# A change to a kernel

A Trainium2 kernel in raw Bass. Each change is traced through the code before it is run; then its result is given, and at the end why.

## The inputs

From the reference program:

~~~python
kernel_name = 'mk_conv_attn_hybrid_d2_conv_nchw768_r4_f5f95c'
~~~

The reference program's inputs, by name, type and shape:

~~~text
x: float32 [8, 192, 16, 16]
L0_conv_conv_w: float32 [192, 220]
L0_conv_conv_b: float32 [192]
L1_attn_wq: float32 [192, 192]
L1_attn_wk: float32 [192, 192]
L1_attn_wv: float32 [192, 192]
L1_ffn_Wg: float32 [8, 192]
L1_ffn_bg: float32 [8]
L1_ffn_W1: float32 [8, 469, 192]
L1_ffn_W2: float32 [8, 469, 192]
L1_ffn_W3: float32 [8, 192, 469]
~~~

## The kernel

This version passes the check below. Parts that the changes do not touch are left out, as marked.

~~~python
from contextlib import ExitStack
import concourse.bass as bass
from concourse import mybir
F32 = mybir.dt.float32
F32R = mybir.dt.float32r
BF16 = mybir.dt.bfloat16
I32 = mybir.dt.int32
U32 = mybir.dt.uint32
ALU = mybir.AluOpType
ACT = mybir.ActivationFunctionType
AX_X = mybir.AxisListType.X
P = 128
IMAGES = 8
SIDE = 16
PIX = SIDE * SIDE
C = 192
CA, CB = P, C - P
HALVES = PIX // P
TILES = IMAGES * HALVES
GROUPS = 32
KERNEL = 7
REACH = KERNEL // 2
NEAR = P + 4 * SIDE
EDGE = REACH * SIDE + REACH
REACHED = 2 * EDGE + 1
TAPS = REACHED + 1
GROW = NEAR + EDGE
SHEAR = GROW + 1
HALF_SPAN = P * SHEAR
IMAGE_SPAN = HALVES * HALF_SPAN
SKEW = P - (PIX - NEAR) - EDGE
LAG = 3
QUARTER = TILES // 4
GANGS = ((0, 2), (2, 5), (5, 8))
EXPERTS = 8
F = 469
FE = F + 1
FT = 4
W12 = 2 * FE
W3C = FT * C
STAGE = 2 * W12 + W3C
WALL = 3 * W12 + 2 * W3C
SLOTS = TILES + EXPERTS - 1
PAD = P
REGION = TILES * P + PAD
EMPTY = EXPERTS * REGION
NO_TOKEN = 1 << 20
ROW = C + 4
EPS_NORM = 1e-12
EPS = 1e-5
NEG = -1e30
SM_SCALE = float(C) ** -0.5
AHEAD = 2
# ... lines 54 to 60 left out
_at = 0
for _n, _w in (("id", P), ("mask", 3 * P), ("wg", 2 * EXPERTS), ("bg", 2 * EXPERTS), ("desc", 2 * EXPERTS), ("base", EXPERTS), ("slot", SLOTS + 1), ("tri", 2 * P)):
    S2[_n] = (_at, _at + _w)
    _at += _w
S2N = _at
def build(nc, x_cm, x_tm, small1, small2, w_all, out):
    xs = nc.dram_tensor("token_rows", (EMPTY + P, ROW), F32).ap()
    near = nc.dram_tensor("near_rows", (IMAGES * IMAGE_SPAN + HALF_SPAN,), F32).ap()
    top = ExitStack()
    with top:
        def sb(name, shape, dt=F32, ctx=top):
            return ctx.enter_context(nc.sbuf_tensor(name, shape, dt))
        def sem(name):
            return top.enter_context(nc.semaphore(name))
        bank = [top.enter_context(nc.psum_tensor(f"bank{i}", [P, 512], F32)) for i in range(8)]
# ... lines 76 to 84 left out
        run = sb("run", [P, EXPERTS])
        posi = sb("posi", [P, TILES], I32)
        def c2(name):
            return s2[:, S2[name][0]:S2[name][1]]
        ident = c2("id")
        early = ExitStack()
        early.enter_context(nc.sbuf_tensor("early_gap", [P, WALL], F32R))
# ... lines 92 to 111 left out
        gnb = sb("gnb", [P, IMAGES, 2], ctx=early)
        ssq = sb("ssq", [P, TILES], ctx=early)
        rn = sb("rn", [P, TILES], ctx=early)
        root = sb("root", [P, TILES], ctx=early)
        emptyt = sb("emptyt", [P, ROW], ctx=early)
        early.close()
        middle = ExitStack()
        middle.enter_context(nc.sbuf_tensor("middle_gap", [P, (EXPERTS - 1) * WALL], F32R))
        xn = sb("xn", [P, HALVES, 2 * CA], ctx=middle)
        XH = sb("XH", [P, 2, 2, PIX], F32R, middle)
        XL = sb("XL", [P, 2, 2, PIX], F32R, middle)
        UH = sb("UH", [P, 2, 2, PIX], F32R, middle)
        uAl = sb("uAl", [P, 2, PIX], F32R, middle)
        V = sb("V", [P, 2, HALVES, C], ctx=middle)
        sc_sb = sb("scores_sb", [P, 3 * P], ctx=middle)
        Pr = sb("probs", [P, 3 * P], ctx=middle)
        PT = sb("probs_t", [P, 3 * P], ctx=middle)
        xn2 = sb("xn2", [P, HALVES, C], ctx=middle)
        x2T = sb("x2T", [P, 2, PIX], ctx=middle)
        tstat = sb("tstat", [P, TILES, 6], ctx=middle)
        ln1 = sb("ln1", [P, TILES, 2], ctx=middle)
        ln2 = sb("ln2", [P, HALVES, 2], ctx=middle)
        lnv = sb("lnv", [P, HALVES], ctx=middle)
        rs0 = sb("rs0", [P, HALVES], ctx=middle)
        newt = sb("newt", [P, 2, TILES], ctx=middle)
        logs = sb("logs", [P, TILES], ctx=middle)
        guess = sb("guess", [P, TILES], ctx=middle)
        smx = sb("smx", [P, 2], ctx=middle)
        rsum = sb("rsum", [P, 2], ctx=middle)
        nmx = sb("nmx", [P, 2], ctx=middle)
        ssum = sb("ssum", [P, 2], ctx=middle)
        lg = sb("lg", [P, 2, EXPERTS], ctx=middle)
        gmx = sb("gmx", [P, 2], ctx=middle)
        oh = sb("oh", [P, 2, EXPERTS], BF16, middle)
        pos = sb("pos", [P, 2], ctx=middle)
        middle.close()
        wall = sb("wall", [P, EXPERTS, WALL], F32R)
        xf = sb("xf", [P, 2 * CA])
        FH = sb("FH", [P, 2, 2, P], F32R)
        FL = sb("FL", [P, 2, 2, P], F32R)
        gh = sb("gh", [P, 2, FT * P])
        HH = sb("HH", [P, 2, FT, P], F32R)
        HL = sb("HL", [P, 2, FT, P], F32R)
        yo = sb("yo", [P, 2, C])
        tiles_i = sb("tiles_i", [P, EXPERTS], I32)
        tiles_f = sb("tiles_f", [P, EXPERTS])
        ends = sb("ends", [P, 2, EXPERTS])
        started = sb("started", [P, SLOTS, EXPERTS])
        picked = sb("picked", [P, SLOTS, EXPERTS])
        per_slot = sb("per_slot", [P, 3, SLOTS])
        slot_expert = sb("slot_expert", [P, SLOTS], I32)
        slot_row = sb("slot_row", [P, SLOTS], I32)
        def on(t, k):
            return not isinstance(t, int) or 0 <= t - k < IMAGES
        def c1(name):
            return s1[:, S1[name][0]:S1[name][1]]
# ... lines 168 to 180 left out
        filled, empty_ready = sem("filled"), sem("empty_ready")
        (xn_ready, xt_ready, xh_ready, xl_ready, u_ready, uh_ready, ul_ready, v_ready, v_copied, s_ready, max_ready,
         exp_ready, pt_ready, pt_copied, o_ready, t2_ready, xn2_ready, t2t_ready, x2_copied, g_ready, oh_ready, pf_ready,
         pos_ready, var_ready, rs_ready, ln_ready, ln1_ready, o_taken, dve2, wall_hi, wall_lo) = (sem(n) for n in (
             "xn_ready", "xt_ready", "xh_ready", "xl_ready", "u_ready", "uh_ready", "ul_ready", "v_ready", "v_copied",
             "s_ready", "max_ready", "exp_ready", "pt_ready", "pt_copied", "o_ready", "t2_ready", "xn2_ready", "t2t_ready",
             "x2_copied", "g_ready", "oh_ready", "pf_ready", "pos_ready", "var_ready", "rs_ready", "ln_ready", "ln1_ready", "o_taken", "dve2", "wall_hi", "wall_lo"))
        group_in, attn_in, attn_split = sem("group_in"), sem("attn_in"), sem("attn_split")
        ln1_var, ln1_log, ln1_guess = sem("ln1_var"), sem("ln1_log"), sem("ln1_guess")
# ... lines 190 to 198 left out
        def _(sp):
            def load_images(g):
                a, z = GANGS[g]
                sp.dma_start(xcm[:, a:z].rearrange("p b t x -> p b (t x)"), x_cm[a:z].rearrange("b p x -> p b x")).then_inc(cm_in[g], 16)
# ... lines 203 to 208 left out
            load_images(2)
            sp.dma_start(rows[:, 0:TILES, 0:C], x_tm).then_inc(tm_in, 16)
            sp.dma_start(s1[:, attn0:S1N], small1[:, attn0:S1N]).then_inc(attn_in, 16)
            sp.wait_ge(empty_ready, 1)
            for e in range(EXPERTS + 1):
                sp.dma_start(xs[REGION * e:REGION * e + P, :], emptyt[:]).then_inc(empty_out, 16)
            def weights_in(e):
                sp.dma_start(stage[:, e % 2], w_all[e]).then_inc(stage_in[e % 2], 16)
# ... lines 217 to 228 left out
            for e in range(2, EXPERTS):
                sp.wait_ge(wall_lo, e - 1)
                sp.wait_ge(wall_q, e - 1)
                weights_in(e)
            sp.wait_ge(scattered, 16 * TILES)
            sp.wait_ge(empty_out, 16 * (EXPERTS + 1))
            sp.wait_ge(table_ready, 1)
            def load_slot(j, par, k):
                if k is not None:
                    sp.wait_ge(slot_in[par], 16 * k)
                sp.wait_ge(table_ready, 1)
                off = sp.value_load(slot_row[0:1, bass.ds(j, 1)], min_val=0, max_val=EMPTY)
                sp.dma_start(rows[:, bass.ds(j, 1), :].rearrange("p a c -> p (a c)"), xs[bass.ds(off, P), :]).then_inc(slot_in[par], 16)
            for j in range(2):
                load_slot(j, j, None)
            with sp.Fori(1, SLOTS // 2) as i:
                for par in range(2):
# ... lines 246 to 250 left out
        def _(pool):
# ... lines 252 to 254 left out
            nc.gpsimd.memset(taps[:].rearrange("p b h c -> p (b h c)"), 1.0).then_inc(filled, 1)
            pool.wait_ge(filled, 2)
            nc.gpsimd.iota(emptyt[:, C + 2:C + 3].bitcast(I32), pattern=[[0, 1]], base=NO_TOKEN, channel_multiplier=0).then_inc(empty_ready, 1)
            nc.gpsimd.iota(rows[:, 0:TILES, C + 2].bitcast(I32), pattern=[[P, TILES]], base=0, channel_multiplier=1).then_inc(filled, 1)
            nc.gpsimd.memset(rows[:, 0:TILES, C + 3], 0.0).then_inc(filled, 1)
            def group_root(g):
                a, z = GANGS[g]
                pool.wait_ge(gvar_ready, g + 1)
                nc.gpsimd.tensor_tensor(grs[:, a:z].rearrange("p b t -> p (b t)"), gvar[:, a:z].rearrange("p b t -> p (b t)"), root[:, 2 * a:2 * z], ALU.pow).then_inc(gstd_ready, 1)
            def pixel_root(b):
                pool.wait_ge(ssq_taken, b + 1)
                at = slice(HALVES * b, HALVES * (b + 1))
                nc.gpsimd.tensor_tensor(rn[:, at], ssq[:, at], root[:, at], ALU.pow).then_inc(rn_ready, 1)
            group_root(0)
            for b in range(IMAGES):
                pixel_root(b)
                if b in (0, 2):
                    group_root(1 + b // 2)
            pool.wait_ge(conv_taken, IMAGES)
            pool.wait_ge(empty_out, 16 * (EXPERTS + 1))
            def scatter_tokens(b):
                pool.wait_ge(pos_ready, b + 1 + AHEAD)
                for h in range(HALVES):
                    j = 2 * b + h
                    pool.indirect_dma_start(out=xs, out_offset=bass.IndirectOffsetOnAxis(ap=posi[:, j:j + 1].bitcast(U32), axis=0),
                                            in_=rows[:, j], in_offset=None,
                                            bounds_check=EMPTY - 1, oob_is_err=False).then_inc(scattered, 16)
            def weights_lo(e, par):
                pool.wait_ge(wall_hi, e + 1)
                pool.wait_ge(tm_in, 16)
                w = wall[:, e]
                nc.gpsimd.tensor_tensor(w[:, W12:2 * W12], stage[:, par, 0:W12], w[:, 0:W12].bitcast(F32), ALU.subtract)
                w3 = w[:, 3 * W12:WALL].rearrange("p (k s c) -> p k s c", s=2, c=C)
                nc.gpsimd.tensor_tensor(w3[:, :, 1], stage[:, par, 2 * W12:STAGE].rearrange("p (k c) -> p k c", c=C),
                                        w3[:, :, 0].bitcast(F32), ALU.subtract).then_inc(wall_lo, 1)
            for t in range(1, IMAGES + 3):
                if t < EXPERTS:
                    weights_lo(t - 1, 1 - t % 2)
                if t >= 3:
                    scatter_tokens(t - 3)
            weights_lo(EXPERTS - 1, (EXPERTS - 1) % 2)
            pool.sem_inc(yo_free, AHEAD)
            def send_slot(j, par):
                if j:
                    pool.wait_ge(out_sent[1 - par], 16 * ((j + 1) // 2))
                    pool.sem_inc(yo_free, 1)
                pool.wait_ge(y_taken, j + 1 + AHEAD)
                pool.wait_ge(tm_in, 16)
                pool.indirect_dma_start(out=out, out_offset=bass.IndirectOffsetOnAxis(ap=rows[:, j, C + 2:C + 3].bitcast(U32), axis=0),
                                        in_=yo[:, par], in_offset=None, bounds_check=TILES * P - 1, oob_is_err=False).then_inc(out_sent[par], 16)
            for j in range(SLOTS):
                send_slot(j, j % 2)
        @block.scalar
        def _(sc):
            sc.preload_act_table_set("natural_log_exp_and_others")
            def norm_pixels(b):
                if b >= 2:
                    sc.wait_ge(fl_ready, b - 1)
                    sc.wait_ge(sq_ready, b - 1)
                for t in range(2):
                    ins = nc.scalar.activation(f32t[:, b % 2, t], xcm[:, b, t], ACT.Identity, scale=grs[:, b, t:t + 1], bias=gnb[:, b, t:t + 1])
                ins.then_inc(f_ready, 1)
            def squares(b):
                sc.wait_ge(f_ready, b + 1)
                if b >= 2:
                    sc.wait_ge(ssq_ready, b - 1)
                nc.scalar.activation(sq[:, b % 2], f32t[:, b % 2], ACT.Square).then_inc(sq_ready, 1)
            def high_pixels(b):
                if b > LAG:
                    sc.wait_ge(conv_ready, b - LAG)
                if b >= 2:
                    sc.wait_ge(gram_ready, b - 1)
                nc.scalar.activation(f2[:, b % (LAG + 1), :, 0], f32t[:, b % 2], ACT.Copy).then_inc(fh_ready, 1)
            def copy_norms(b):
                sc.wait_ge(rnb_ready, b + 1)
                if b >= 2:
                    sc.wait_ge(gram_taken, b - 1)
                nc.scalar.activation(rnb[:, b % 2], bank[4][:, 0:PIX], ACT.Copy).then_inc(rnb_copied, 1)
            def copy_taps(b):
                sc.wait_ge(taps_t_ready, b + 1)
                if b >= 2:
                    sc.wait_ge(conv_ready, b - 1)
                nc.scalar.activation(tapsT[:, b % 2], bank[6][0:TAPS, 0:PIX], ACT.Copy).then_inc(taps_copied, 1)
# ... lines 338 to 359 left out
            sc.wait_ge(empty_out, 16 * (EXPERTS + 1))
            for s in (xn_ready, rs_ready, xh_ready, exp_ready, x2_copied, uh_ready, pt_copied, v_copied):
                sc.sem_inc(s, AHEAD)
            def weights_hi(part, e, par, loaded):
                if part == 0:
                    sc.wait_ge(conv_taken, IMAGES)
                    sc.wait_ge(stage_in[par], 16 * loaded)
                    sc.sem_inc(held, 1)
                w = wall[:, bass.ds(e, 1), :].rearrange("p a c -> p (a c)")
                if part == 0:
                    nc.scalar.activation(w[:, 0:W12], stage[:, par, 0:W12], ACT.Copy)
                elif part == 1:
                    nc.scalar.activation(w[:, 2 * W12:3 * W12], stage[:, par, W12:2 * W12], ACT.Copy)
                else:
                    w3 = w[:, 3 * W12:WALL].rearrange("p (k s c) -> p k s c", s=2, c=C)
                    nc.scalar.activation(w3[:, :, 0], stage[:, par, 2 * W12:STAGE].rearrange("p (k c) -> p k c", c=C), ACT.Copy).then_inc(wall_hi, 1)
            def step(t, par, loaded):
                if isinstance(t, int) and t == 1:
                    sc.wait_ge(ln1_ready, 2)
                if on(t, 0):
                    sc.wait_ge(xt_ready, t + 1 + AHEAD)
                    nc.scalar.activation(XH[:, par].rearrange("p t x -> p (t x)"), bank[0][:], ACT.Copy).then_inc(xh_ready, 1)
                if on(t, 1):
                    sc.wait_ge(max_ready, t + AHEAD)
                    nc.scalar.activation(Pr[:, 0:P], sc_sb[:, 0:P], ACT.Exp, scale=SM_SCALE, bias=nmx[:, 0:1], accum_out=ssum[:, 0:1])
                    nc.scalar.activation(Pr[:, P:3 * P], sc_sb[:, P:3 * P], ACT.Exp, scale=SM_SCALE, bias=nmx[:, 1:2],
                                         accum_out=ssum[:, 1:2]).then_inc(exp_ready, 1)
                if on(t, 0):
                    sc.wait_ge(u_ready, t + 1 + AHEAD)
                    nc.scalar.activation(UH[:, par].rearrange("p t x -> p (t x)"), bank[1][:], ACT.Copy).then_inc(uh_ready, 1)
                if on(t, 2):
                    sc.wait_ge(var_ready, t - 1 + AHEAD)
                    sc.wait_ge(rs_ready, t - 2 + AHEAD)
                    nc.scalar.activation(lnv[:], ln2[:, :, 1], ACT.Ln, bias=eps_c[:, 0:1]).then_inc(ln_ready, 1)
                    sc.wait_ge(ln_ready, t - 1)
                    nc.scalar.activation(rs0[:], lnv[:], ACT.Exp, scale=-0.5).then_inc(rs_ready, 1)
                if on(t, 1):
                    sc.wait_ge(pt_ready, t + AHEAD)
                    nc.scalar.activation(PT[:], bank[4][:, 0:3 * P], ACT.Copy).then_inc(pt_copied, 1)
                if on(t, -1):
                    norm_image(t)
                if on(t, 0):
                    sc.wait_ge(v_ready, t + 1 + AHEAD)
                    nc.scalar.activation(V[:, par].rearrange("p h c -> p (h c)"), bank[2][:, 0:HALVES * C], ACT.Copy).then_inc(v_copied, 1)
                if loaded is not None:
                    weights_hi(0, t - 1, 1 - par, loaded)
                if loaded is not None:
                    weights_hi(1, t - 1, 1 - par, loaded)
                if on(t, 2):
                    sc.wait_ge(t2t_ready, t - 1 + AHEAD)
                    nc.scalar.activation(x2T[:].rearrange("p t x -> p (t x)"), bank[6][:], ACT.Copy).then_inc(x2_copied, 1)
                if loaded is not None:
                    weights_hi(2, t - 1, 1 - par, loaded)
            def norm_image(t):
                sc.wait_ge(xt_ready, t + 1 + AHEAD)
                sc.sem_inc(held, 1)
                for h in range(HALVES):
                    j = 2 * t + (2 + h)
                    src = rows[:, bass.ds(j, 1), 0:C].rearrange("p a c -> p (a c)")
                    nb, rs = (ln1[:, bass.ds(j, 1), k:k + 1].rearrange("p a k -> p (a k)") for k in range(2))
                    nc.scalar.activation(xn[:, h, 0:C], src, ACT.Identity, scale=rs, bias=nb)
                    ins = nc.scalar.activation(xn[:, h, C:2 * CA], src[:, CA:C], ACT.Identity, scale=rs, bias=nb)
                ins.then_inc(xn_ready, 1)
            def guess_factors(lo, hi, n):
                sc.wait_ge(ln1_var, n)
                nc.scalar.activation(logs[:, lo:hi], ln1[:, lo:hi, 1], ACT.Ln, bias=eps_c[:, 0:1]).then_inc(ln1_log, 1)
                sc.wait_ge(ln1_log, n)
                nc.scalar.activation(guess[:, lo:hi], logs[:, lo:hi], ACT.Exp, scale=-0.5).then_inc(ln1_guess, 1)
            guess_factors(0, QUARTER, 1)
            sc.wait_ge(ln1_ready, 1)
            norm_image(-1)
            for t in range(3):
                step(t, t % 2, (t - 1) // 2 + 1 if t else None)
                if t == 0:
                    guess_factors(QUARTER, TILES, 2)
            with sc.Fori(1, IMAGES // 2 - 1) as i:
                for u in range(2):
                    step(2 * i + (u + 1), 1 - u, i + 1)
            for t in range(IMAGES - 1, IMAGES + 3):
                step(t, t % 2, (t - 1) // 2 + 1 if t < IMAGES else None)
            sc.wait_ge(pos_ready, IMAGES + AHEAD)
            for part in range(3):
                weights_hi(part, EXPERTS - 1, (EXPERTS - 1) % 2, EXPERTS // 2)
# ... lines 443 to 445 left out
            def ffn_step(j, par, back, mid, nxt):
                if back:
                    sc.wait_ge(gt_ready, j + AHEAD)
                    nc.scalar.activation(HH[:, 1 - par].rearrange("p k x -> p (k x)"), bank[5][:], ACT.Copy).then_inc(hh_ready, 1)
                if mid:
                    sc.wait_ge(h1_ready, j + 1 + AHEAD)
                    nc.scalar.activation(gh[:, par, 0:FE], bank[1 + 2 * par][:, 0:FE], ACT.Silu).then_inc(silu_ready, 1)
                if nxt:
                    sc.wait_ge(fxt_ready, j + 2 + AHEAD)
                    nc.scalar.activation(FH[:, 1 - par].rearrange("p t x -> p (t x)"), bank[0][:, 0:2 * P], ACT.Copy).then_inc(fh2_ready, 1)
# ... lines 456 to 464 left out
        def _(ve):
            steps = [0]
            def link(ins):
                steps[0] += 1
                ins.then_inc(dve, 1)
                ve.wait_ge(dve, steps[0])
            nc.vector.memset(eps_c[:], EPS).then_inc(prep_ready, 1)
            def low_parts(hi, lo, raw, width):
                nc.vector.tensor_tensor(lo[:], raw[:, 0:width], hi[:, 0:width].bitcast(F32), ALU.subtract)
                return nc.vector.tensor_tensor(hi[CB:P, width:2 * width], raw[CB:P, width:2 * width],
                                               hi[CB:P, width:2 * width].bitcast(F32), ALU.subtract)
            def moments(g):
# ... lines 477 to 485 left out
                nc.vector.tensor_copy(m[:, :, :, 0], st[:, :, :, 1])
                link(nc.vector.tensor_tensor(s, st[:, :, :, 1], st[:, :, :, 1], ALU.mult))
                nc.vector.scalar_tensor_tensor(out=m[:, :, :, 1], in0=st[:, :, :, 2], scalar=2.0 / PIX, in1=s,
                                               op0=ALU.mult, op1=ALU.add).then_inc(gstat_in, 1)
            def group_factors(g):
                a, z = GANGS[g]
                n = z - a
                ve.wait_ge(gstat_ready, g + 1)
                for t in range(2):
                    c0 = 8 * a + 4 * n * t
                    ins = nc.vector.tensor_reduce(mv[:, a:z, t], bank[7][:, c0:c0 + 4 * n].rearrange("p (b e k) -> p b k e", e=2, k=2), AX_X, ALU.add)
                link(ins)
                link(nc.vector.tensor_tensor(gvar[:, a:z], mv[:, a:z, :, 0], mv[:, a:z, :, 0], ALU.mult))
                nc.vector.scalar_tensor_tensor(out=gvar[:, a:z], in0=mv[:, a:z, :, 1], scalar=EPS, in1=gvar[:, a:z],
                                               op0=ALU.add, op1=ALU.subtract).then_inc(gvar_ready, 1)
            def group_shift(g):
                a, z = GANGS[g]
                ve.wait_ge(gstd_ready, g + 1)
                nc.vector.scalar_tensor_tensor(out=gnb[:, a:z], in0=mv[:, a:z, :, 0], scalar=-1.0, in1=grs[:, a:z],
                                               op0=ALU.mult, op1=ALU.mult).then_inc(gnorm_ready, 1)
            def take_squares(b):
                ve.wait_ge(ssq_ready, b + 1)
                nc.vector.tensor_scalar(ssq[:, HALVES * b:HALVES * (b + 1)], bank[5][:, 0:HALVES], EPS_NORM * EPS_NORM, None, ALU.max).then_inc(ssq_taken, 1)
            def take_gram(b):
                ve.wait_ge(gram_ready, b + 1)
                ve.wait_ge(rnb_copied, b + 1)
                ve.wait_ge(filled, 3)
                if b >= 2:
                    ve.wait_ge(near_out[b % 2], 16 * (b // 2))
                for h in range(HALVES):
                    c0, q0 = EDGE * (1 - h), (PIX - NEAR) * h
                    ins = nc.vector.scalar_tensor_tensor(out=gram[:, b % 2, h, c0:c0 + NEAR], in0=bank[2 + b % 2][:, NEAR * h:NEAR * (h + 1)],
                                                         scalar=rn[:, HALVES * b + h:HALVES * b + h + 1], in1=rnb[:, b % 2, q0:q0 + NEAR],
                                                         op0=ALU.mult, op1=ALU.mult)
                ins.then_inc(gram_taken, 1)
            def spread_norms(b):
                ve.wait_ge(rn_ready, b + 1)
                ve.wait_ge(small2_in, 16)
                if b >= 2:
                    ve.wait_ge(rnb_ready, b - 1)
                wide = [P, HALVES, P]
                nc.vector.tensor_tensor(spread[:, b % 2], ident.rearrange("p (a q) -> p a q", a=1).to_broadcast(wide),
                                        rn[:, HALVES * b:HALVES * (b + 1)].rearrange("p (h a) -> p h a", a=1).to_broadcast(wide),
                                        ALU.mult).then_inc(spread_ready, 1)
            def split_pixels(b):
                par = b % (LAG + 1)
                ve.wait_ge(fh_ready, b + 1)
                nc.vector.tensor_tensor(f2[:, par, :, 1], f32t[:, b % 2], f2[:, par, :, 0].bitcast(F32), ALU.subtract).then_inc(fl_ready, 1)
                nc.vector.tensor_copy(fQ[0:CB, b % 2], f2[0:CB, par, 1, 0].bitcast(F32))
                ve.wait_ge(fl_ready, b + 1)
                nc.vector.tensor_copy(fQ[CB:P, b % 2], f2[CB:P, par, 1, 1].bitcast(F32)).then_inc(fq_ready, 1)
            def take_conv(b):
                ve.wait_ge(conv_ready, b + 1)
                ve.wait_ge(tm_in, 16)
                dst = rows[:, HALVES * b:HALVES * (b + 1), 0:C]
                nc.vector.tensor_tensor(dst, bank[b % 2][:, 0:HALVES * C].rearrange("p (h c) -> p h c", c=C), dst, ALU.add).then_inc(conv_taken, 1)
            moments(0)
            group_factors(0)
# ... lines 544 to 550 left out
                if 0 <= i - 1 < IMAGES:
                    take_gram(i - 1)
                if i < IMAGES:
                    spread_norms(i)
                    split_pixels(i)
                if i in (0, 2):
                    moments(1 + i // 2)
                    group_factors(1 + i // 2)
                    group_shift(1 + i // 2)
                if i == IMAGES:
                    ve.wait_ge(m_split, 2)
                    low_parts(mH, mL, bank[7], 2 * CA)
                    low_parts(vwH, vwL, c1("wv"), C).then_inc(attn_split, 1)
                if i >= LAG:
                    take_conv(i - LAG)
            ve.wait_ge(empty_out, 16 * (EXPERTS + 1))
            for s in (var_ready, o_taken, xn2_ready, xl_ready, max_ready, ul_ready, oh_ready, t2_ready, pos_ready):
                ve.sem_inc(s, AHEAD)
            ve.wait_ge(small2_in, 16)
            nc.vector.tensor_copy(tri_sb[:], c2("tri"))
            nc.vector.tensor_copy(run[:], c2("base"))
            LINKS = 19
            def hold():
                ve.sem_inc(held, 1)
            def newton(link, x, y, to, t):
                link(nc.vector.tensor_tensor(t, y, y, ALU.mult))
                link(nc.vector.scalar_tensor_tensor(out=t, in0=t, scalar=-0.5, in1=x, op0=ALU.mult, op1=ALU.mult))
                return nc.vector.scalar_tensor_tensor(out=to, in0=t, scalar=1.5, in1=y, op0=ALU.add, op1=ALU.mult)
            def token_stats(lo, hi):
                for j in range(lo, hi):
                    ins = nc.vector.bn_stats(tstat[:, j], rows[:, j, 0:C])
                link(ins)
                for j in range(lo, hi):
                    ins = nc.vector.bn_aggr(ln1[:, j], tstat[:, j])
                ins.then_inc(ln1_var, 1)
            def token_factors(lo, hi, n):
                x, t, y = newt[:, 0, lo:hi], newt[:, 1, lo:hi], ln1[:, lo:hi, 1]
                ve.wait_ge(ln1_var, n)
                link(nc.vector.tensor_scalar(x, y, EPS, None, ALU.add))
                ve.wait_ge(ln1_guess, n)
                link(newton(link, x, guess[:, lo:hi], y, t))
                nc.vector.scalar_tensor_tensor(out=ln1[:, lo:hi, 0], in0=ln1[:, lo:hi, 0], scalar=-1.0, in1=y,
                                               op0=ALU.mult, op1=ALU.mult).then_inc(ln1_ready, 1)
            ve.wait_ge(conv_taken, IMAGES)
            token_stats(0, QUARTER)
            token_factors(0, QUARTER, 1)
            def step(t, par, weights=True):
                done = [0]
                def link(ins):
                    done[0] += 1
                    ins.then_inc(dve2, 1)
                    ve.wait_ge(dve2, LINKS * t + done[0])
                wide = [P, HALVES, EXPERTS]
                if on(t, 2):
                    ve.wait_ge(o_ready, t - 1 + AHEAD)
                    link(nc.vector.reciprocal(rsum[:], ssum[:]))
                if on(t, 0):
                    ve.wait_ge(xh_ready, t + 1 + AHEAD)
                    nc.vector.tensor_tensor(XL[:, par].rearrange("p t x -> p (t x)"), bank[0][:],
                                            XH[:, par].rearrange("p t x -> p (t x)").bitcast(F32), ALU.subtract).then_inc(xl_ready, 1)
                if isinstance(t, int) and t == 0:
                    token_stats(QUARTER, TILES)
                if on(t, 1):
                    ve.wait_ge(s_ready, t + AHEAD)
                    hold()
                    nc.vector.tensor_tensor_reduce(out=sc_sb[:, 0:P], in0=bank[3][:, 0:P], in1=c2("mask")[:, 0:P], scale=1.0, scalar=NEG,
                                                   op0=ALU.add, op1=ALU.max, accum_out=smx[:, 0:1])
                    link(nc.vector.tensor_tensor_reduce(out=sc_sb[:, P:3 * P], in0=bank[3][:, P:3 * P], in1=c2("mask")[:, P:3 * P], scale=1.0,
                                                        scalar=NEG, op0=ALU.add, op1=ALU.max, accum_out=smx[:, 1:2]))
                    nc.vector.tensor_scalar(nmx[:], smx[:], -SM_SCALE, None, ALU.mult).then_inc(max_ready, 1)
                if on(t, 2):
                    for h in range(HALVES):
                        row = rows[:, bass.ds(2 * t + (h - 4), 1), 0:C].rearrange("p a c -> p (a c)")
                        ins = nc.vector.scalar_tensor_tensor(out=row, in0=bank[5][:, C * h:C * (h + 1)], scalar=rsum[:, h:h + 1], in1=row,
                                                             op0=ALU.mult, op1=ALU.add)
                    ins.then_inc(o_taken, 1)
                    ve.wait_ge(o_taken, t - 1 + AHEAD)
                    hold()
                    for h in range(HALVES):
                        ins = nc.vector.bn_stats(tstat[:, h], rows[:, bass.ds(2 * t + (h - 4), 1), 0:C].rearrange("p a c -> p (a c)"))
                    link(ins)
                    hold()
                    for h in range(HALVES):
                        ins = nc.vector.bn_aggr(ln2[:, h], tstat[:, h])
                    ins.then_inc(var_ready, 1)
                if on(t, 0):
                    ve.wait_ge(uh_ready, t + 1 + AHEAD)
                    nc.vector.tensor_tensor(uAl[:, par], bank[1][:, 0:PIX], UH[:, par, 0].bitcast(F32), ALU.subtract)
                    nc.vector.tensor_tensor(UH[CB:P, par, 1], bank[1][CB:P, PIX:2 * PIX], UH[CB:P, par, 1].bitcast(F32), ALU.subtract).then_inc(ul_ready, 1)
                if on(t, 2):
                    ve.wait_ge(var_ready, t - 1 + AHEAD)
                    link(nc.vector.tensor_scalar(newt[:, 0, 0:2], ln2[:, :, 1], EPS, None, ALU.add))
                    ve.wait_ge(rs_ready, t - 1 + AHEAD)
                    link(newton(link, newt[:, 0, 0:2], rs0[:], ln2[:, :, 1], newt[:, 1, 0:2]))
                    hold()
                    nc.vector.tensor_copy(rows[:, bass.ds(2 * t - 4, 2), C:C + 2], ln2[:]).then_inc(t2_ready, 1)
                    ve.wait_ge(t2t_ready, t - 2 + AHEAD)
                    for h in range(HALVES):
                        row = rows[:, bass.ds(2 * t + (h - 4), 1), 0:C].rearrange("p a c -> p (a c)")
                        ins = nc.vector.tensor_scalar(xn2[:, h], row, ln2[:, h, 0:1], ln2[:, h, 1:2], ALU.subtract, ALU.mult)
                    ins.then_inc(xn2_ready, 1)
                if on(t, 3):
                    ve.wait_ge(g_ready, t - 2 + AHEAD)
                    desc = c2("desc").rearrange("p (h e) -> p h e", h=2)
                    link(nc.vector.tensor_tensor(lg[:], bank[7][:, 0:2 * EXPERTS].rearrange("p (h e) -> p h e", h=2),
                                                 c2("bg").rearrange("p (h e) -> p h e", h=2), ALU.add))
                    link(nc.vector.tensor_reduce(gmx[:], lg[:], AX_X, ALU.max))
                    link(nc.vector.tensor_tensor(lg[:], lg[:], gmx[:].rearrange("p (h a) -> p h a", a=1).to_broadcast(wide), ALU.is_ge))
                    link(nc.vector.tensor_tensor(lg[:], lg[:], desc, ALU.mult))
                    link(nc.vector.tensor_reduce(gmx[:], lg[:], AX_X, ALU.max))
                    nc.vector.tensor_tensor(oh[:], lg[:], gmx[:].rearrange("p (h a) -> p h a", a=1).to_broadcast(wide), ALU.is_equal).then_inc(oh_ready, 1)
                if weights:
                    ve.wait_ge(wall_hi, t - 1)
                    w = wall[CB:P, bass.ds(t - 2, 1), 2 * W12:3 * W12].rearrange("p a c -> p (a c)")
                    nc.vector.tensor_tensor(w, stage[CB:P, par, W12:2 * W12], w.bitcast(F32), ALU.subtract).then_inc(wall_q, 1)
                if on(t, 3):
                    ve.wait_ge(pf_ready, t - 2 + AHEAD)
                    r1 = run[:].rearrange("p (h e) -> p h e", h=1).to_broadcast(wide)
                    link(nc.vector.tensor_tensor(lg[:], bank[7][:, 2 * EXPERTS:4 * EXPERTS].rearrange("p (h e) -> p h e", h=2), r1, ALU.add))
                    link(nc.vector.tensor_tensor(lg[:], lg[:], oh[:], ALU.mult))
                    nc.vector.tensor_tensor(run[:], run[:], bank[7][:, 4 * EXPERTS:5 * EXPERTS], ALU.add)
                    link(nc.vector.tensor_reduce(pos[:], lg[:], AX_X, ALU.add))
                    hold()
                    nc.vector.tensor_copy(posi[:, bass.ds(2 * t - 6, 2)], pos[:]).then_inc(pos_ready, 1)
                if done[0] < LINKS:
                    ve.sem_inc(dve2, LINKS - done[0])
                assert done[0] <= LINKS
            for t in range(3):
                step(t, t % 2, t > 1)
                if t == 0:
                    token_factors(QUARTER, TILES, 2)
            with ve.Fori(1, IMAGES // 2 - 1) as i:
                for u in range(2):
                    step(2 * i + (u + 1), 1 - u)
            for t in range(IMAGES - 1, IMAGES + 3):
                step(t, t % 2, t <= IMAGES)
            ve.wait_ge(pos_ready, IMAGES + AHEAD)
            link(nc.vector.scalar_tensor_tensor(out=tiles_i[:], in0=run[:], scalar=float(P - 1), in1=c2("base"), op0=ALU.add, op1=ALU.subtract))
            link(nc.vector.tensor_scalar(tiles_i[:], tiles_i[:], P.bit_length() - 1, None, ALU.logical_shift_right))
            nc.vector.tensor_copy(tiles_f[:], tiles_i[:])
            link(nc.vector.tensor_copy(ends[:, 0], tiles_i[:]))
            for n, d in enumerate((1, 2, 4)):
                a, z = n % 2, 1 - n % 2
                nc.vector.tensor_copy(ends[:, z, 0:d], ends[:, a, 0:d])
                link(nc.vector.tensor_tensor(ends[:, z, d:EXPERTS], ends[:, a, d:EXPERTS], ends[:, a, 0:EXPERTS - d], ALU.add))
            starts = ends[:, 0]
            link(nc.vector.tensor_tensor(starts, ends[:, 1], tiles_f[:], ALU.subtract))
            wide = [P, SLOTS, EXPERTS]
            slot = c2("slot")[:, 0:SLOTS]
            slot3 = slot.rearrange("p (j a) -> p j a", a=1).to_broadcast(wide)
            def over_slots(v):
                return v.rearrange("p (a e) -> p a e", a=1).to_broadcast(wide)
            nc.vector.tensor_scalar(per_slot[:, 2], slot, ends[:, 1, EXPERTS - 1:EXPERTS], float(EMPTY), ALU.is_ge, ALU.mult)
            nc.vector.scalar_tensor_tensor(out=tiles_f[:], in0=starts, scalar=float(P), in1=run[:], op0=ALU.mult, op1=ALU.add)
            link(nc.vector.tensor_tensor(started[:], slot3, over_slots(starts), ALU.is_ge))
            link(nc.vector.tensor_tensor(picked[:], started[:], over_slots(tiles_f[:]), ALU.mult))
            link(nc.vector.tensor_reduce(per_slot[:, 1], picked[:], AX_X, ALU.max))
            nc.vector.tensor_reduce(per_slot[:, 0], started[:], AX_X, ALU.add)
            link(nc.vector.scalar_tensor_tensor(out=per_slot[:, 1], in0=c2("slot")[:, 1:SLOTS + 1], scalar=-float(P), in1=per_slot[:, 1],
                                                op0=ALU.mult, op1=ALU.add))
            nc.vector.tensor_scalar(slot_expert[:], per_slot[:, 0], -1.0, None, ALU.add)
            nc.vector.tensor_tensor(slot_row[:], per_slot[:, 1], per_slot[:, 2], ALU.max).then_inc(table_ready, 1)
            nc.vector.memset(gh[:, :, FE:FT * P], 0.0)
            ve.wait_ge(wall_hi, EXPERTS)
            raw, w = stage[:, (EXPERTS - 1) % 2], wall[:, EXPERTS - 1]
            nc.vector.tensor_tensor(w[CB:P, 2 * W12:3 * W12], raw[CB:P, W12:2 * W12], w[CB:P, 2 * W12:3 * W12].bitcast(F32), ALU.subtract).then_inc(wall_q, 1)
            for s in (fx_ready, fl2_ready, gh_ready, hl_ready, y_taken):
                ve.sem_inc(s, AHEAD)
            def norm_slot(j, par, loaded):
                ve.wait_ge(slot_in[par], 16 * loaded)
                ve.wait_ge(fxt_ready, j + AHEAD)
                row = rows[:, bass.ds(j, 1), :].rearrange("p a c -> p (a c)")
                mean, rs = row[:, C:C + 1], row[:, C + 1:C + 2]
                nc.vector.tensor_scalar(xf[:, 0:C], row[:, 0:C], mean, rs, ALU.subtract, ALU.mult)
                nc.vector.tensor_scalar(xf[:, C:2 * CA], row[:, CA:C], mean, rs, ALU.subtract, ALU.mult).then_inc(fx_ready, 1)
            def ffn_step(j, par, back, mid, nxt, after=None):
                if back:
                    ve.wait_ge(hh_ready, j + AHEAD)
                    nc.vector.tensor_tensor(HL[:, 1 - par].rearrange("p k x -> p (k x)"), bank[5][:],
                                            HH[:, 1 - par].rearrange("p k x -> p (k x)").bitcast(F32), ALU.subtract).then_inc(hl_ready, 1)
                if mid:
                    ve.wait_ge(h_ready, j + 1 + AHEAD)
                    ve.wait_ge(silu_ready, j + 1 + AHEAD)
                    nc.vector.tensor_tensor(gh[:, par, 0:FE], gh[:, par, 0:FE], bank[2 + 2 * par][:, 0:FE], ALU.mult).then_inc(gh_ready, 1)
                if nxt:
                    ve.wait_ge(fh2_ready, j + 2 + AHEAD)
                    nc.vector.tensor_tensor(FL[:, 1 - par].rearrange("p t x -> p (t x)"), bank[0][:, 0:2 * P],
                                            FH[:, 1 - par].rearrange("p t x -> p (t x)").bitcast(F32), ALU.subtract).then_inc(fl2_ready, 1)
                if after is not None:
                    norm_slot(j + 2, par, after)
                if back:
# ... lines 742 to 744 left out
                    row = rows[:, bass.ds(j - 1, 1), 0:C].rearrange("p a c -> p (a c)")
                    nc.vector.tensor_tensor(yo[:, 1 - par], y[:, C:2 * C], row, ALU.add).then_inc(dve3, 1)
                    ve.wait_ge(dve3, j)
                    nc.vector.tensor_tensor(yo[:, 1 - par], yo[:, 1 - par], y[:, 0:C], ALU.add).then_inc(y_taken, 1)
            norm_slot(0, 0, 1)
            ffn_step(-1, 1, False, False, True, 1)
# ... lines 751 to 755 left out
            for j in range(SLOTS - 5, SLOTS - 1):
                ffn_step(j, j % 2, True, True, True, j // 2 + 2 if j + 2 < SLOTS else None)
            ffn_step(SLOTS - 1, 0, True, True, False)
            ffn_step(SLOTS, 1, True, False, False)
        @block.tensor
        def _(pe):
            gm = c1("gm").rearrange("p (t n) -> p t n", t=2)
            def group_sums(g):
                a, z = GANGS[g]
                n = z - a
                pe.wait_ge(gstat_in, g + 1)
                for m in range(2):
                    c0 = 8 * a + 4 * n * m
                    for t in range(2):
                        mm = nc.tensor.matmul(bank[7][:, c0:c0 + 4 * n], gm[:, t, CA * m:CA * (m + 1)],
                                              mq[:, a:z, t, :, :].rearrange("p b e k -> p b (e k)"), start=(t == 0), stop=(t == 1))
                mm.then_inc(gstat_ready, 1)
            def products(dst, xh_a, xl_a, xh_b, xl_b, y_a, yl_a, y_q, more=False):
                nc.tensor.matmul(dst, xh_a, y_a, start=True, stop=False)
                nc.tensor.matmul(dst, xh_a, yl_a, start=False, stop=False)
                nc.tensor.matmul(dst, xl_a, y_a, start=False, stop=False)
                nc.tensor.matmul(dst, xh_b, y_q, start=False, stop=False)
                return nc.tensor.matmul(dst, xl_b, y_q, start=False, stop=not more)
            def pixel_sums(b):
                pe.wait_ge(sq_ready, b + 1)
                if b:
                    pe.wait_ge(ssq_taken, b)
                one = c1("one")
                for h in range(HALVES):
                    for t in range(2):
                        mm = nc.tensor.matmul(bank[5][:, h:h + 1], sq[:, b % 2, t, P * h:P * (h + 1)], one[:, t:t + 1], start=(t == 0), stop=(t == 1))
                mm.then_inc(ssq_ready, 1)
            def near_norms(b):
                pe.wait_ge(spread_ready, b + 1)
                if b:
                    pe.wait_ge(rnb_copied, b)
                nc.tensor.matmul(bank[4][:, 0:PIX], c1("beside"), spread[:, b % 2].rearrange("p h q -> p (h q)"), start=True, stop=True).then_inc(rnb_ready, 1)
            def turn_taps(b):
                pe.wait_ge(taps_in[b % LAG], 16 * (b // LAG + 1))
                pe.wait_ge(filled, 4)
                if b:
                    pe.wait_ge(taps_copied, b)
                else:
                    pe.wait_ge(wtap_copied, 1)
                for h in range(HALVES):
                    mm = nc.tensor.transpose(bank[6][0:TAPS, P * h:P * (h + 1)], taps[:, b % LAG, h], ident)
                mm.then_inc(taps_t_ready, 1)
            def conv(b):
                if b >= 2:
                    pe.wait_ge(conv_taken, b - 1)
                par = b % (LAG + 1)
                for h in range(HALVES):
                    t = slice(P * h, P * (h + 1))
                    dst = bank[b % 2][:, C * h:C * (h + 1)]
                    nc.tensor.matmul(dst, f2[:, par, 0, 0, t], cfH[:, 0:C], start=(h == 0), stop=False)
                    nc.tensor.matmul(dst, f2[:, par, 0, 0, t], cfL[:], start=False, stop=False)
                    nc.tensor.matmul(dst, f2[:, par, 0, 1, t], cfH[:, 0:C], start=False, stop=False)
                    nc.tensor.matmul(dst, f2[:, par, 1, 0, t], cfH[:, C:2 * C], start=False, stop=False)
                    nc.tensor.matmul(dst, f2[:, par, 1, 1, t], cfH[:, C:2 * C], start=False, stop=False)
            def conv_taps(b):
                pe.wait_ge(taps_copied, b + 1)
                for h in range(HALVES):
                    mm = nc.tensor.matmul(bank[b % 2][:, C * h:C * (h + 1)], tapsT[:, b % 2, P * h:P * (h + 1)], wtap[:], start=False, stop=(h == HALVES - 1))
                mm.then_inc(conv_ready, 1)
# ... lines 820 to 865 left out
            def step(t, par):
                old = 1 - par
                if on(t, 1):
                    pe.wait_ge(ul_ready, t + AHEAD)
                    pe.wait_ge(max_ready, t - 1 + AHEAD)
                    for h in range(HALVES):
                        q, k = slice(P * h, P * (h + 1)), slice(0, P * (h + 1))
# ... lines 873 to 880 left out
                if on(t, 0):
                    pe.wait_ge(xl_ready, t + 1 + AHEAD)
                    pe.wait_ge(ul_ready, t + AHEAD)
                    for m in range(2):
# ... lines 885 to 906 left out
                if on(t, 3):
                    pe.wait_ge(x2_copied, t - 2 + AHEAD)
                    pe.wait_ge(pos_ready, t - 3 + AHEAD)
                    wg = c2("wg")
                    for h in range(HALVES):
# ... lines 912 to 930 left out
                if on(t, -1):
                    pe.wait_ge(xn_ready, t + 2 + AHEAD)
                    pe.wait_ge(xl_ready, t + 1 + AHEAD)
                    for part in range(2):
                        for h in range(HALVES):
# ... lines 936 to 956 left out
            for s in (fxt_ready, h1_ready, h_ready, gt_ready, y_ready):
                pe.sem_inc(s, AHEAD)
            def ffn_step(j, par, back, mid, nxt, w_back=None):
                def expert(j):
                    pe.wait_ge(table_ready, 1)
                    e = pe.value_load(slot_expert[0:1, bass.ds(j, 1)], min_val=0, max_val=EXPERTS - 1)
                    def cols(p0, p1, c0, c1):
                        return wall[p0:p1, bass.ds(e, 1), c0:c1].rearrange("p a c -> p (a c)")
                    return cols
# ... lines 966 to 1013 left out
    def a_bb(m):
        return np.stack([m[:CA], np.concatenate([m[CA:], m[CA:]])], 1)
    def a_b0(m):
        return np.stack([m[:CA], np.concatenate([m[CA:], np.zeros_like(m[CA:])])], 1)
    def a_0b(m):
        return np.stack([m[:CA], np.concatenate([np.zeros_like(m[CA:]), m[CA:]])], 1)
    def cols_a_bb(m):
        return np.concatenate([m[:, :CA], m[:, CA:], m[:, CA:]], 1)
# ... lines 1022 to 1043 left out
    mask = np.concatenate([causal, np.zeros((P, P), f), causal], 1)
# ... lines 1045 to 1060 left out
def kernel(x, L0_conv_conv_w, L0_conv_conv_b, L1_attn_wq, L1_attn_wk, L1_attn_wv, L1_ffn_Wg, L1_ffn_bg, L1_ffn_W1, L1_ffn_W2, L1_ffn_W3):
# ... lines 1062 to 1068 left out
    for name, a in ins:
        arrays["in_" + name] = np.ascontiguousarray(a)
        args.append(nc.dram_tensor("in_" + name, a.shape, mybir.dt.from_np(a.dtype), kind="ExternalInput").ap())
    out = nc.dram_tensor("out_rows", (TILES * P, C), F32, kind="ExternalOutput").ap()
# ... lines 1073 to 1077 left out
~~~

## The check

Each version is built for the chip and then run in the instruction-level simulator with its race detector on. The run must end, and the outputs must be finite and agree with the reference within bounds. A version can fail by a data race, a semaphore race, a deadlock, NaN or inf, wrong values, a read of memory that it has not written, or a refusal by the build. The simulator fills memory that was never written with NaN and refuses most reads of bytes that still belong to an earlier tile.

## Change 1, to the kernel above

~~~diff
--- before.py
+++ after.py
@@ -136,7 +136,6 @@
         newt = sb("newt", [P, 2, TILES], ctx=middle)
         logs = sb("logs", [P, TILES], ctx=middle)
         guess = sb("guess", [P, TILES], ctx=middle)
-        smx = sb("smx", [P, 2], ctx=middle)
         rsum = sb("rsum", [P, 2], ctx=middle)
         nmx = sb("nmx", [P, 2], ctx=middle)
         ssum = sb("ssum", [P, 2], ctx=middle)
@@ -288,6 +287,8 @@
                 nc.gpsimd.tensor_tensor(w3[:, :, 1], stage[:, par, 2 * W12:STAGE].rearrange("p (k c) -> p k c", c=C),
                                         w3[:, :, 0].bitcast(F32), ALU.subtract).then_inc(wall_lo, 1)
             for t in range(1, IMAGES + 3):
+                if t >= 3:
+                    pool.wait_ge(pos_ready, t - 2 + AHEAD)
                 if t < EXPERTS:
                     weights_lo(t - 1, 1 - t % 2)
                 if t >= 3:
@@ -381,8 +382,8 @@
                     nc.scalar.activation(XH[:, par].rearrange("p t x -> p (t x)"), bank[0][:], ACT.Copy).then_inc(xh_ready, 1)
                 if on(t, 1):
                     sc.wait_ge(max_ready, t + AHEAD)
-                    nc.scalar.activation(Pr[:, 0:P], sc_sb[:, 0:P], ACT.Exp, scale=SM_SCALE, bias=nmx[:, 0:1], accum_out=ssum[:, 0:1])
-                    nc.scalar.activation(Pr[:, P:3 * P], sc_sb[:, P:3 * P], ACT.Exp, scale=SM_SCALE, bias=nmx[:, 1:2],
+                    nc.scalar.activation(Pr[:, 0:P], sc_sb[:, 0:P], ACT.Exp, scale=-1.0, bias=nmx[:, 0:1], accum_out=ssum[:, 0:1])
+                    nc.scalar.activation(Pr[:, P:3 * P], sc_sb[:, P:3 * P], ACT.Exp, scale=-1.0, bias=nmx[:, 1:2],
                                          accum_out=ssum[:, 1:2]).then_inc(exp_ready, 1)
                 if on(t, 0):
                     sc.wait_ge(u_ready, t + 1 + AHEAD)
@@ -569,7 +570,7 @@
             ve.wait_ge(small2_in, 16)
             nc.vector.tensor_copy(tri_sb[:], c2("tri"))
             nc.vector.tensor_copy(run[:], c2("base"))
-            LINKS = 19
+            LINKS = 18
             def hold():
                 ve.sem_inc(held, 1)
             def newton(link, x, y, to, t):
@@ -591,9 +592,14 @@
                 link(newton(link, x, guess[:, lo:hi], y, t))
                 nc.vector.scalar_tensor_tensor(out=ln1[:, lo:hi, 0], in0=ln1[:, lo:hi, 0], scalar=-1.0, in1=y,
                                                op0=ALU.mult, op1=ALU.mult).then_inc(ln1_ready, 1)
+            def low_tokens(t, par):
+                ve.wait_ge(xh_ready, t + 1 + AHEAD)
+                nc.vector.tensor_tensor(XL[:, par].rearrange("p t x -> p (t x)"), bank[0][:],
+                                        XH[:, par].rearrange("p t x -> p (t x)").bitcast(F32), ALU.subtract).then_inc(xl_ready, 1)
             ve.wait_ge(conv_taken, IMAGES)
             token_stats(0, QUARTER)
             token_factors(0, QUARTER, 1)
+            low_tokens(0, 0)
             def step(t, par, weights=True):
                 done = [0]
                 def link(ins):
@@ -604,20 +610,15 @@
                 if on(t, 2):
                     ve.wait_ge(o_ready, t - 1 + AHEAD)
                     link(nc.vector.reciprocal(rsum[:], ssum[:]))
-                if on(t, 0):
-                    ve.wait_ge(xh_ready, t + 1 + AHEAD)
-                    nc.vector.tensor_tensor(XL[:, par].rearrange("p t x -> p (t x)"), bank[0][:],
-                                            XH[:, par].rearrange("p t x -> p (t x)").bitcast(F32), ALU.subtract).then_inc(xl_ready, 1)
                 if isinstance(t, int) and t == 0:
                     token_stats(QUARTER, TILES)
                 if on(t, 1):
                     ve.wait_ge(s_ready, t + AHEAD)
                     hold()
-                    nc.vector.tensor_tensor_reduce(out=sc_sb[:, 0:P], in0=bank[3][:, 0:P], in1=c2("mask")[:, 0:P], scale=1.0, scalar=NEG,
-                                                   op0=ALU.add, op1=ALU.max, accum_out=smx[:, 0:1])
-                    link(nc.vector.tensor_tensor_reduce(out=sc_sb[:, P:3 * P], in0=bank[3][:, P:3 * P], in1=c2("mask")[:, P:3 * P], scale=1.0,
-                                                        scalar=NEG, op0=ALU.add, op1=ALU.max, accum_out=smx[:, 1:2]))
-                    nc.vector.tensor_scalar(nmx[:], smx[:], -SM_SCALE, None, ALU.mult).then_inc(max_ready, 1)
+                    nc.vector.tensor_tensor_reduce(out=sc_sb[:, 0:P], in0=bank[3][:, 0:P], in1=c2("mask")[:, 0:P], scale=-SM_SCALE, scalar=-NEG,
+                                                   op0=ALU.add, op1=ALU.min, accum_out=nmx[:, 0:1])
+                    nc.vector.tensor_tensor_reduce(out=sc_sb[:, P:3 * P], in0=bank[3][:, P:3 * P], in1=c2("mask")[:, P:3 * P], scale=-SM_SCALE,
+                                                   scalar=-NEG, op0=ALU.add, op1=ALU.min, accum_out=nmx[:, 1:2]).then_inc(max_ready, 1)
                 if on(t, 2):
                     for h in range(HALVES):
                         row = rows[:, bass.ds(2 * t + (h - 4), 1), 0:C].rearrange("p a c -> p (a c)")
@@ -663,6 +664,8 @@
                     ve.wait_ge(wall_hi, t - 1)
                     w = wall[CB:P, bass.ds(t - 2, 1), 2 * W12:3 * W12].rearrange("p a c -> p (a c)")
                     nc.vector.tensor_tensor(w, stage[CB:P, par, W12:2 * W12], w.bitcast(F32), ALU.subtract).then_inc(wall_q, 1)
+                if on(t, -1):
+                    low_tokens(t + 1, 1 - par)
                 if on(t, 3):
                     ve.wait_ge(pf_ready, t - 2 + AHEAD)
                     r1 = run[:].rearrange("p (h e) -> p h e", h=1).to_broadcast(wide)
~~~

### Trace

1. The diff, hunk by hunk.
 - `smx` [P, 2] is removed from `middle`, so `rsum`, `nmx`, `ssum`, `lg`, `gmx`, `oh` and `pos` move down.
 - Pool gains `pool.wait_ge(pos_ready, t - 2 + AHEAD)` before `weights_lo` for t >= 3.
 - Both scalar `Exp` calls change scale from `SM_SCALE` to -1.0. They touch `sc_sb`, `nmx`, `Pr` and `ssum`.
 - `LINKS` goes from 19 to 18 (semaphore `dve2`).
 - A new vector helper `low_tokens(t, par)` waits on `xh_ready`, reads `bank[0]` and `XH`, writes `XL`, and increments `xl_ready`. `low_tokens(0, 0)` is called before vector `step(0)`.
 - The same block is removed from `on(t, 0)` in the vector `step`.
 - The score reductions take scale -SM_SCALE, scalar -NEG and op1 `min`, and write `nmx` directly. The second increments `max_ready`.
 - `low_tokens(t + 1, 1 - par)` is inserted under `on(t, -1)`, after the weights block and before the `pf_ready` block.

2. `smx`. Its readers were the removed `tensor_scalar(nmx[:], smx[:], ...)` and its writers the two reductions, both rewritten. No printed line names it afterwards. The space shrinks. Closed.

3. Pool wait. At iteration t the old order was `weights_lo(t - 1, ...)` and then `scatter_tokens(t - 3)`, which waits `pos_ready, b + 1 + AHEAD` = t - 2 + AHEAD, the same value as the new wait. Does waiting sooner close a cycle through `wall_lo`?
 SP loads expert e after `wait_ge(wall_lo, e - 1)`, which Pool iteration e - 1 gives. That iteration now needs `pos_ready` at e - 3 + AHEAD, from vector step e - 1.
 Scalar uses expert e in step e + 1 (`weights_hi(0, t - 1, ...)`) for e = 0 to 6.
 For e = 4: Pool iteration 3 needs `pos_ready` 3, the first position result, from vector step 3. Vector step 3 needs `wall_hi` 2, from scalar step 2. With the new `low_tokens(4)` it also needs scalar step 4's `XH`, hence scalar step 3 finished and expert 2 loaded, which needs `wall_lo` 1 and `wall_q` 1, from Pool iteration 1 and vector step 2. Every arrow points backwards. For e = 7: Pool iteration 6 needs vector step 6, which needs scalar step 6's weights, expert 5, loaded after `wall_lo` 4 from Pool iteration 4. That also points backwards. No cycle through this wait.

4. Exponent sign. With the combination scaled, `sc_sb` holds -SM_SCALE * (score + mask), and `nmx` is its minimum, which is -SM_SCALE * max. Scalar forms exp(-1.0 * sc_sb + nmx) = exp(SM_SCALE * s - SM_SCALE * max). Masked entries are large and positive in `sc_sb`, so their exponent is large and negative and the result is 0. The start value -NEG = 1e30 is neutral for `min`. The algebra holds if the scale multiplies the add's result. The Trainium skill does not say where this instruction applies the scale; even a scale applied to the operands leaves the mask to decide, and this remains a small open point.

5. Ordering of `nmx`. Both reductions are vector instructions, and `max_ready` is attached to the second. Scalar waits `max_ready, t + AHEAD` before it reads `nmx[:, 0:1]` and `nmx[:, 1:2]`. VectorE is a strict FIFO by the Trainium skill's PSUM page, so the second completing covers the first. Does the new earlier write of `nmx` overrun the previous image's `Exp` read? The write at step t follows `s_ready`, and the old write of `sc_sb`, which the same `Exp` reads, sat at the same place. Whatever guarded `sc_sb` guards `nmx`. The skipped scores link has no vector reader left.

6. `LINKS`. Counting links in the full step: reciprocal 1, bn_stats 1, EPS add 1, newton 2 inner plus 1 outer, the gate block 5, the position block 3. That is 14 after the change and 15 before. The passing 19 is also above its 15, because `if done[0] < LINKS: ve.sem_inc(dve2, LINKS - done[0])` pads each step. With 18, each step adds 18, and `LINKS * t + done[0]` uses the same constant. The assertion 14 <= 18 holds. Closed by the padding line.

7. `low_tokens(0, 0)` before the steps. It waits `xh_ready` >= 0 + 1 + 2 = 3. Scalar preloads 2 with `sc.sem_inc(s, AHEAD)`, and step 0 adds one after `xt_ready` 3. Before that, scalar runs `guess_factors(0, QUARTER, 1)`, waits `ln1_ready` 1 and calls `norm_image(-1)`. `ln1_ready` 1 comes from `token_factors(0, QUARTER, 1)`, which stands before `low_tokens(0, 0)`. PE's transposes for image 0 need `xn_ready` and the `xl_ready` preload of 2 (t = -1: 0 + 2). This call ends.

8. Vector step 0. `on(0, 2)`, `on(0, 1)` and `on(0, 3)` are false. `token_stats(QUARTER, TILES)` runs and gives `ln1_var` 2. `on(0, 0)` takes the `uh_ready` 3 block. `weights` is `t > 1`, so False. Then `on(0, -1)`: 0 <= 1 < 8 is true, so `low_tokens(1, 1)` runs and executes `ve.wait_ge(xh_ready, t + 1 + AHEAD)` = 1 + 1 + 2 = 4.
 Who supplies 4? The `xh_ready` count is 2 from the preload, 3 after scalar step 0 and 4 after scalar step 1's `XH` copy.

9. What does scalar step 1 need before that copy? Its first lines are `if isinstance(t, int) and t == 1:` and `sc.wait_ge(ln1_ready, 2)`. The Python loop `for t in range(3)` makes t an int, so the wait is emitted. It stands ahead of `if on(t, 0):` and the `XH` activation.
 Who brings `ln1_ready` to 2? Only `token_factors` increments it. The first call gave 1. The second is in the vector's loop: `step(t, t % 2, t > 1)` and then `if t == 0: token_factors(QUARTER, TILES, 2)`, which comes after vector step 0 has returned.
 The vector queue therefore holds, in order, the wait `xh_ready` >= 4 and then the instructions that raise `ln1_ready` to 2. The scalar queue holds the wait `ln1_ready` >= 2 and then the copy that raises `xh_ready` to 4. Each is behind the other.

10. Could another increment break this? Each printed `ln1_ready` increment is in `token_factors`, and `ln1_ready` is in no `sem_inc` list. `xh_ready` appears in the scalar preload and in the `XH` activation only. `guess_factors(QUARTER, TILES, 2)` raises `ln1_log` and `ln1_guess`, not `ln1_ready`. Before the change, vector step 0 waited only for `xh_ready` 3, and the wait for 4 came in vector step 1, after `token_factors(QUARTER, TILES, 2)`; the move is what reverses the order.

11. Remaining places. For a middle step such as t = 4, `low_tokens(5)` needs scalar step 5's copy, which needs PE's `on(4, -1)` transposes with `xl_ready` 4 + 1 + 2 = 7; vector step 3 gave that. At t = 7, `on(7, -1)` is false, so there are eight `low_tokens` calls in all and the `xl_ready` total is unchanged. Parts of PE's `step` are left out and are not needed for the finding.

12. Weighing. The softmax rewrite, `LINKS` and the Pool wait close, apart from the point on the scale. The cycle between vector step 0 and scalar step 1 depends on no timing and is met on every schedule, before any attention output exists. The forecast is a deadlock with vector at `xh_ready` >= 4 and scalar at `ln1_ready` >= 2.

Verdict before the run: it deadlocks (chance of passing: 2 in 100).

### Result

The version deadlocked.

~~~text
DeadlockException: Deadlock detected!
simulate(): machine quiescent with 6 timeline(s) still parked — deadlock:
  Core 0: DVE waits for ACT, ACT waits for DVE.
  The program has branches, so an instruction said to be still to come may never run.
  Core 0: DVE is stuck at I-1387 (TensorTensor, kernel.py:597): xh_ready (Sem148) is 3 and must be >= 4. ACT I-697 (Activation, kernel.py:382) would add 1, but comes 1 instruction after I-696, where ACT is stuck; 4 more instructions would add to it.
  Core 0: ACT is stuck at I-696 (EventSemaphore, just before kernel.py:382): ln1_ready (Sem172) is 1 and must be >= 2. DVE I-1399 (TensorScalarPtr, kernel.py:593) would add 1, but comes 7 instructions after I-1387, where DVE is stuck.
  Core 0: PE is stuck at I-2692 (EventSemaphore, just before kernel.py:891): xl_ready (Sem149) is 3 and must be >= 4. DVE I-1387 (TensorTensor, kernel.py:597) would add 1, but DVE is stuck at it; 4 more instructions would add to it.
  Core 0: SP is stuck at I-110 (EventSemaphore, just before kernel.py:215): wall_lo (Sem176) is 0 and must be >= 1. PL I-280 (TensorTensor, kernel.py:287) would add 1, but comes 2 instructions after I-278, where PL is stuck; 7 more instructions would add to it.
  Core 0: PL is stuck at I-278 (EventSemaphore, just before kernel.py:285): wall_hi (Sem175) is 0 and must be >= 1. ACT I-718 (Activation, kernel.py:376) would add 1, but comes 15 instructions after I-696, where ACT is stuck; 5 more instructions would add to it.
~~~

## Trying a fix

Step 9 of the trace found it: DVE's wait for `xh_ready` 4 in `low_tokens(1, 1)` precedes `token_factors(QUARTER, TILES, 2)`, while ACT waits for `ln1_ready` 2 before its copy. PE, SP and PL trail. The repair places those factors before that wait.

~~~diff
--- before.py
+++ after.py
@@ -666,4 +666,6 @@
                     nc.vector.tensor_tensor(w, stage[CB:P, par, W12:2 * W12], w.bitcast(F32), ALU.subtract).then_inc(wall_q, 1)
                 if on(t, -1):
+                    if isinstance(t, int) and t == 0:
+                        token_factors(QUARTER, TILES, 2)
                     low_tokens(t + 1, 1 - par)
                 if on(t, 3):
@@ -681,6 +683,4 @@
             for t in range(3):
                 step(t, t % 2, t > 1)
-                if t == 0:
-                    token_factors(QUARTER, TILES, 2)
             with ve.Fori(1, IMAGES // 2 - 1) as i:
                 for u in range(2):
~~~

`token_factors` needs `ln1_var` 2, given earlier in vector step 0, and `ln1_guess` 2, which follows scalar step 0 and needs no image 1 data. So `ln1_ready` reaches 2 and the copy can raise `xh_ready` to 4. The call count and `dve` total stay. `XL` reuse follows the scores through `s_ready`. The remaining risks are the scale and `min` of the reductions, which no vector step had reached, and left-out PE lines. Chance of passing: 85 in 100.

The patched version passed the check.

The run confirms that the order no longer deadlocks; the patched version was not run on a chip. The patch cures the fault and keeps the whole change. The forecast says that `ln1_guess` 2 "needs no image 1 data", but scalar step 0, which it follows, calls `norm_image(0)`, and that reads rows 2 and 3, which are image 1, with first-quarter factors. That the reuse of `XL` follows `s_ready` rests on PE's score lines, which are left out. Scalar's `sc.wait_ge(ln1_ready, 2)` could instead stand just before `norm_image(t)`; no run tried that, and none tested the hunks apart.

## Why change 1 failed

Each queue runs in order, so two waits that each stand ahead of the increment the other needs can never end, on any schedule, when nothing else in reach supplies the counts; step 10 shows that nothing did here. Before the change, vector step 0 waited for one `XH` copy fewer, and the second factors stood ahead of the wait for `xh_ready` 4. The Trainium skill's hang page lists unsatisfiable semaphore waits as a cause of hangs, so a chip would be expected to hang too.

The trace in hindsight. Steps 8 to 10 decided it, and they hold. Recounted: 14 links against `LINKS` 18, and 15 before; eight `low_tokens` calls; `pos_ready` 3 at Pool iteration 3; `xl_ready` 7 at t = 4. Step 4 left open where the reduction applies its scale; the patched version keeps those lines and its outputs agree in the simulator, which settles nothing about the chip. Step 5 leaned on whatever guarded `sc_sb`: the printed guard is vector's `ve.wait_ge(uh_ready, t + 1 + AHEAD)`, since scalar's `UH` copy stands behind both `Exp` calls. Step 7 leaned on PE transposes whose lines are left out. The early Pool wait of step 3 also stays in the patched version.

To carry over. When a block with a semaphore wait is moved earlier in one engine's queue, list the increments that now stand behind it, one-time set-up calls between the first iterations included, and check whether the engine it waits for needs one of them first, directly or through other engines.
